# A change to a kernel

A Trainium2 kernel in Tile. Each change is traced through the code before it is run; then its result is given, and at the end why.

## The inputs

From the reference program:

~~~python
kernel_name = 'mk_xattn_seq_d4_seqx_r4_0c78a6'
~~~

The reference program's inputs, by name, type and shape:

~~~text
x: float32 [8, 256, 512]
ctx_2048: float32 [8, 256, 512]
mask_BxS2_bf1: bool [8, 256]
mask_Bx1xSxS2_ff0: float32 [8, 1, 256, 256]
L0_xattn_ln1_w: float32 [512]
L0_xattn_ln1_b: float32 [512]
L0_xattn_q_w: float32 [512, 512]
L0_xattn_q_b: float32 [512]
L0_xattn_k_w: float32 [512, 512]
L0_xattn_k_b: float32 [512]
L0_xattn_v_w: float32 [512, 512]
L0_xattn_v_b: float32 [512]
L0_xattn_cproj_w: float32 [512, 512]
L0_xattn_cproj_b: float32 [512]
L0_xattn_ln2_w: float32 [512]
L0_xattn_ln2_b: float32 [512]
L0_xattn_fc_w: float32 [512, 2048]
L0_xattn_fc_b: float32 [2048]
L0_xattn_proj_w: float32 [2048, 512]
L0_xattn_proj_b: float32 [512]
L1_xattn_w_q: float32 [512, 512]
L1_xattn_w_k: float32 [512, 512]
L1_xattn_w_v: float32 [512, 512]
L1_xattn_w_o: float32 [512, 512]
L1_xattn_alpha: float32 []
L2_xattn_Wq: float32 [512, 512]
L2_xattn_bq: float32 [512]
L2_xattn_Wk: float32 [512, 128]
L2_xattn_bk: float32 [128]
L2_xattn_Wv: float32 [512, 128]
L2_xattn_bv: float32 [128]
L2_xattn_Wo: float32 [512, 512]
L2_xattn_bo: float32 [512]
L2_xattn_gamma: float32 [512]
L2_xattn_beta: float32 [512]
L3_xattn_Wq: float32 [512, 512]
L3_xattn_Wk: float32 [512, 512]
L3_xattn_Wv: float32 [512, 512]
L3_xattn_Wo: float32 [512, 512]
L3_xattn_ln_gamma: float32 [512]
L3_xattn_ln_beta: float32 [512]
L3_xattn_gate: float32 [1]
~~~

## The kernel

This version passes the check below. Parts that the changes do not touch are left out, as marked.

~~~python
from contextlib import ExitStack
import concourse.bass as bass
import concourse.tile as tile
from concourse import mybir
from concourse.masks import make_identity
from concourse._compat import with_exitstack
F = mybir.dt.float32
R = mybir.dt.float32r
U8 = mybir.dt.uint8
AF = mybir.ActivationFunctionType
ALU = mybir.AluOpType
AX = mybir.AxisListType
PSUM = bass.MemoryType.PSUM
STAGE = 4
P = 128
D = 512
PASSES = ((0, 0), (0, 1), (1, 0))
MMUS = 1.0 / 2400.0
B0, B0E = 6.2, 9.0
B2, B3 = 13, 5.0
LEAD = 4
N3, NFA = 0, 4
PRIO = 100
BURST = 4000
EL2 = 18.0
GA, GC = 0.044715, 0.7978845608028654
COLS = [
    ("qb0", 4), ("kb0", 4), ("vb0", 4), ("l1w", 4), ("l1b", 4), ("l2w", 4), ("l2b", 4),
    ("fcb", 16), ("bq2", 4), ("bk2", 1), ("lng", 4), ("lnb", 4),
]
COFF = {}
_o = 0
for _n, _c in COLS:
    COFF[_n] = (_o, _c)
    _o += _c
NCOL = _o
ROWS = ["cproj_b", "proj_b", "bo2", "g2", "b2", "bv2r"]
WORDS = dict(a=2048, b=1024, c=512)
def S(s):
    o = []
    for p in s.split(","):
        k, r = p[0], p[1:].split("-")
        o += [f"{k}{i}" for i in range(int(r[0]), int(r[-1]) + 1)]
    return o
SMALL = dict(sm1=8, st6=4, negm=3, mhl3=3, mhl=2, mx=2, mT=3)
C0_SB = dict(wk="a0-1", wv="a6-7", wq="a8-9", xs="a2-5", x8="a10-11", stg="b0-2", nat="b3-6", vo="b7-8,b11",
             h="b9-10", xt="c0-3", bc="c4-5", m="c6-9")
A0_SB = dict(stack="a12-15", wc="a0-1", w8="a2-5", x8="a10-11", at="a6-7", stg="b3,b4,b6",
             P="b5,b0-2", V="b12,b11", vo="b7", nat="b8,b9", h="b10", hc="c0-3", xt="c4-7", pa="c8-9", bc="c10")
FA_SB = dict(fw="a8-9", pw="a2-3", gs="a4-5", ys="a10-11", stg="b3,b4,b6", hl="c0-3", hr="b7-8", xt="c0-3", x32="c4-7", bc="b9")
FF_SB = dict(fw="a8-9,a12-13", pw="a2-3,a14-15", gs="a4-5,a0-1", ys="a10-11", stg="b3,b4,b12,b1", hl="b10,b5",
             hr="b6,b11,b7,b8", xt="c0-1,c5-7,c9", bc="c10")
L_SB = dict(wq="a12-13", wo="a0-1", ws="a8-9,a2", x8="a4-5,a3", es="a6", cp="a7", at="a10-11", stack="a14-15",
            ks="b0,b1", P="b2,b6,b7", nat="b3,b4", h="b5,b10,b9,b8", am="b11,b12", nd="c0-1,c4", xt="c2", p1="c3",
            bc="c5-7", V="c8,c10,c9")
L3_SB = dict(L_SB, wk="a8-9", wv="a2,a7", x8="a4-5", st5="a3", vo="b3,b4", V="b11,b12",
             xt="c2", x32="c3,c9", pa="c8,c10")
ALLP = list(range(8))
PH_PS = dict(pp=[0, 1, 2], sm=[3, 4], st=[5, 6], av=[7])
@with_exitstack
def tile_xattn_stack(
    ctx: ExitStack,
    tc: tile.TileContext,
    x: bass.AP,
    ctxn: bass.AP,
    ctxT: bass.AP,
# ... lines 67 to 91 left out
):
    nc = tc.nc
    NTOK = x.shape[0]
    NB = NTOK // 256
    NG = NB // 2
    ctx.enter_context(nc.allow_non_contiguous_dma(reason="small strided loads"))
    const = ctx.enter_context(tc.tile_pool(name="const", bufs=1))
    pool = ctx.enter_context(tc.tile_pool(name="slots", bufs=1, reuse_waits="tile"))
    banks = ctx.enter_context(tc.tile_pool(name="banks", bufs=1, space=PSUM, reuse_waits="tile"))
    uid = [0]
    used = {}
    def nm(s):
        uid[0] += 1
        return f"{s}_{uid[0]}"
    class Phase:
        def __init__(self, sb, ps):
            self.sb = {k: S(v) for k, v in sb.items()}
            self.ps = ps
        def _next(self, ring):
            k = tuple(ring)
            used[k] = used.get(k, -1) + 1
            return ring[used[k] % len(ring)]
        def T(self, shape, dt, tag):
            shape = list(shape)
            if tag in SMALL:
                return pool.tile(shape, dt, tag=tag, bufs=SMALL[tag], name=nm(tag))
            s = self._next(self.sb[tag])
            words = WORDS[s[0]]
            t = pool.tile([P, words], dt, tag=s, bufs=1, name=nm(tag))
            n = 1
            for d in shape[1:]:
                n *= d
            assert n <= words, (tag, s, shape)
            t = t[: shape[0], :n]
            if len(shape) > 2:
                names = [f"d{i}" for i in range(1, len(shape))]
                t = t.rearrange(
                    f"p ({' '.join(names)}) -> p {' '.join(names)}", **{k: d for k, d in zip(names[1:], shape[2:])}
                )
            return t
        def T8(self, tag="x8"):
            t = self.T([P, 2, 2, 2, 256], R, tag)
            return [t[:, 0], t[:, 1]]
        def PS(self, tag):
            b = self._next(self.ps[tag])
            return banks.tile([P, D], F, tag=f"bank{b}", bufs=1, name=nm(tag))
    def dram(shape, name):
        return tc.dram_tile(shape, F, name=nm(name))
    def fp(ap):
        return ap.bitcast(F)
    ident = const.tile([P, P], F, name="ident")
    make_identity(nc, ident)
    ones32 = const.tile([P, 32], F, name="ones32")
    nc.gpsimd.memset(ones32, 1.0)
    mhalf = const.tile([P, 4], F, name="mhalf")
    nc.gpsimd.memset(mhalf, -0.5)
    def split(stg, w, scale=None, lo=None):
        lo = lo or nc.gpsimd
        if scale is None:
            nc.scalar.copy(w[:, 0], stg)
            lo.tensor_tensor(w[:, 1], stg, fp(w[:, 0]), ALU.subtract)
        else:
            nc.scalar.activation(w[:, 0], stg, AF.Copy, scale=scale)
            nc.vector.scalar_tensor_tensor(w[:, 1], stg, scale, fp(w[:, 0]), ALU.mult, ALU.subtract)
    def load_w(ph, src, tag, scale=None, lo=None, stag="stg"):
        ws = []
        v = src.rearrange("(i k p) n -> i p k n", k=2, p=P)
        n = src.shape[1]
        for i in range(v.shape[0]):
            stg = ph.T([P, 2, n], F, stag)
            nc.sync.dma_start(out=stg, in_=v[i])
            w = ph.T([P, 2, 2, n], R, tag)
            split(stg, w, scale, lo)
            ws.append(w)
        return ws
    def load_hl(ph, drs, tag):
        ws = []
        for d in drs:
            w = ph.T([P, 2, 2, D], R, tag)
            nc.sync.dma_start(out=fp(w), in_=d)
            ws.append(w)
        return ws
    def sel(ws, j, kc):
        return ws[kc // 2][:, j, kc % 2, :]
    def feat_mm(pt, ws, ft, xs, n=D):
# ... lines 177 to 188 left out
    def tok_mm(pt, xs, tt, ws, n=D):
        k = 0
        for kc in range(4):
            for xj, wj in PASSES:
                nc.tensor.matmul(
                    pt[:, :n],
                    lhsT=sel(xs, xj, kc)[:, tt * P : (tt + 1) * P],
                    rhs=sel(ws, wj, kc),
                    start=(k == 0),
                    stop=(k == 11),
                )
                k += 1
        return 12 * n * MMUS
    def run(gen):
        for _ in gen:
            pass
# ... lines 205 to 218 left out
    class Fillers:
        def __init__(self):
            self.q = []
            self.now = 0.0
            self.acc = 0.0
            self.step = 0
        def add(self, gen, hot=False):
            e = [gen, 0.0]
            if hot:
                self.q.insert(sum(1 for x in self.q if x[2]), e + [True])
            else:
                self.q.append(e + [False])
            return gen
        def tick(self, us, budget):
            self.now += us
            self.acc = min(self.acc + budget, 8.0)
            while self.acc > 0.0 and self.one():
                pass
        def one(self):
            for e in self.q:
                if e[1] <= self.now:
                    self.adv(e)
                    return True
            return False
        def adv(self, e):
            try:
                c = next(e[0])
            except StopIteration:
                self.q.remove(e)
                return
            if c < 0.0:
                e[1] = self.now - c
            else:
                self.now += c
                self.acc -= c
        def until(self, cond):
            n = 0
            while not cond():
                self.adv(self.q[0])
                n += 1
                assert n < 9000
        def drain(self):
            while self.q:
                if not self.one():
                    self.now = min(e[1] for e in self.q)
# ... lines 264 to 277 left out
    def to_feat(ph, tiles, w=None, b=None, tag="x8"):
        n = len(tiles)
        N = n * P
        m = 4 // n
        xs = ph.T8(tag) if n == 2 else [ph.T([P, 2, 2, N], R, tag) for _ in range(2)]
# ... lines 283 to 301 left out
        return xs
    def feat_out(ph, b, xs, wq, qd, biases):
        g, bb = divmod(b, 2)
        for f2 in range(2):
# ... lines 306 to 328 left out
        def free(self):
            free_h.append(self.slot)
    def load_pair(ph, src, tag="h"):
        if ph.sb[tag][0][0] == "b":
            t = ph.T([P, 2, D], F, tag)
            nc.sync.dma_start(out=t, in_=src)
            return [t[:, 0], t[:, 1]]
        ts = []
        for i in range(2):
            t = ph.T([P, D], F, tag)
            nc.sync.dma_start(out=t, in_=src[:, i])
            ts.append(t)
        return ts
    class Lazy:
        def __init__(self, ph):
            self.ph, self.t = ph, None
        def __getitem__(self, i):
            if self.t is None:
                self.t = self.ph.T8("at")
            return self.t[i]
    free_h = []
    def take_pair(ph, src):
        s = free_h.pop(0)
        t = pool.tile([P, WORDS[s[0]]], F, tag=s, bufs=1, name=nm("h"))[:, : 2 * D].rearrange("p (i d) -> p i d", i=2)
        nc.sync.dma_start(out=t, in_=src)
        r = Pair([t[:, 0], t[:, 1]])
        r.slot = s
        return r
    def nat_d(name):
        return [[dram([2, 2, P, 256], name) for _ in range(4)] for _ in range(NG)]
    xp = x.rearrange("(b i p) d -> b p i d", i=2, p=P)
    cp_ = ctxn.rearrange("(b i p) d -> b p i d", i=2, p=P)
    outp = out.rearrange("(b i p) d -> b p i d", i=2, p=P)
    hd = [dram([P, 2, D], "hd") for _ in range(NB)]
    h1d = [dram([P, 2, D], "h1d") for _ in range(NB)]
    h2d = [dram([P, 2, D], "h2d") for _ in range(NB)]
    k0d, q0d, k3d, q3d = (nat_d(n) for n in ("k0d", "q0d", "k3d", "q3d"))
    v0d = [dram([P, 2, D], "v0d") for _ in range(NB)]
    v3d = [dram([P, 2, D], "v3d") for _ in range(NB)]
    q2d = [[dram([2, 96, 4, 256], "q2d") for _ in range(2)] for _ in range(NB)]
    k2d = [dram([96, 4, 2, 256], "k2d") for _ in range(4)]
    avd = [[dram([P, D], "avd") for _ in range(4)] for _ in range(NB)]
    med = [dram([P, 2, 2, D], "med") for _ in range(2)]
    wkvd = dram([P, 2, 2, D], "wkvd")
    mnd = [dram([P, 2, 2, D], "mnd") for _ in range(2)]
    ph1 = Phase(C0_SB, dict(pp=ALLP))
    def load_ctx(ph, g):
        xs = []
        v = ctxT[:, g * D : (g + 1) * D].rearrange("(i k p) n -> i p k n", k=2, p=P)
        for i in range(2):
            stg = ph.T([P, 2, D], F, "stg")
            nc.sync.dma_start(out=stg, in_=v[i])
            t = ph.T([P, 2, 2, D], R, "xs")
            split(stg, t, None, nc.vector)
            xs.append(t)
        return xs
    wk = load_w(ph1, wk0, "wk")
    xs0 = load_ctx(ph1, 0)
    colst = const.tile([P, NCOL], F, name="colst")
    nc.sync.dma_start(out=colst, in_=cols_in)
    scal = const.tile([P, 2], F, name="scal")
# ... lines 390 to 394 left out
    mb0 = ph1.T([NB, 256], R, "m")
    nc.vector.tensor_scalar(mb0, mrow, 1.0, 2.0**100, ALU.subtract, ALU.mult)
    anyv = const.tile([NB, 1], F, name="anyv")
    nc.vector.tensor_reduce(anyv, mrow, AX.X, ALU.max)
    anyv_d = dram([NB, 1], "anyv_d")
    nc.sync.dma_start(out=anyv_d, in_=anyv)
    anyb = const.tile([P, NB], F, name="anyb")
    nc.sync.dma_start(out=anyb, in_=anyv_d.rearrange("b o -> o b").to_broadcast([P, NB]))
    mrow_d = dram([NB, 256], "mrow_d")
    nc.sync.dma_start(out=mrow_d, in_=mrow)
    mb0_d = dram([NB, 256], "mb0_d")
    nc.sync.dma_start(out=mb0_d, in_=fp(mb0))
    def cols(name):
        o, n = COFF[name]
        return colst[:, o : o + n]
    def col(name, i):
        return cols(name)[:, i : i + 1]
    def bcrow(ph, name):
        t = ph.T([P, D], F, "bc")
        i = ROWS.index(name)
        nc.sync.dma_start(out=t, in_=rows_in[i : i + 1, :].to_broadcast([P, D]))
        return t
    SC32 = 1.0 / 32.0**0.5
    qbs = const.tile([P, 4], F, name="qbs")
    nc.vector.tensor_scalar(qbs, cols("qb0"), SC32, None, ALU.mult)
    def values(ph, xs, tts, wv, vd):
        for kt in range(2):
            pt = ph.PS("pp")
            c = tok_mm(pt, xs, tts + kt, wv)
            V = ph.T([P, D], F, "vo")
            nc.scalar.copy(V, pt)
            nc.sync.dma_start(out=vd[:, kt], in_=V)
            yield c
    TR = 8 * 2 * P * MMUS
    class Features:
        def __init__(self, ph, src, w, bias, tag):
            self.__dict__.update(ph=ph, w=w, bias=bias)
            self.hs = load_pair(ph, src, tag)
        def make(self):
            layer_norm_tiles(self.ph, self.hs, 1e-5)
            return to_feat(self.ph, self.hs, self.w, self.bias)
    def kv0(g, xs):
        mbc = ph1.T([P, D], F, "bc")
        nc.sync.dma_start(
            out=mbc, in_=mrow_d.rearrange("b t -> (b t)")[g * D : (g + 1) * D].unsqueeze(0).to_broadcast([P, D])
        )
        for ft in range(4):
            pt = ph1.PS("pp")
            c = feat_mm(pt, wk, ft, xs)
            k32 = ph1.T([P, D], F, "xt")
            nc.vector.scalar_tensor_tensor(k32, pt, col("kb0", ft), mbc, ALU.add, ALU.mult)
            nat = ph1.T([P, 2, 2, 256], R, "nat")
            k3 = k32.rearrange("p (b t) -> p b t", b=2)
            nc.scalar.copy(nat[:, :, 0, :], k3)
            nc.gpsimd.tensor_tensor(nat[:, :, 1, :], k3, fp(nat[:, :, 0, :]), ALU.subtract)
            nc.sync.dma_start(
                out=k0d[g][ft].rearrange("b j p t -> p (b j) t"), in_=fp(nat.rearrange("p b j t -> p (b j) t"))
            )
            yield c
        for bb in range(2):
            yield from values(ph1, xs, 2 * bb, wv, v0d[2 * g + bb])
    wv = load_w(ph1, wv0, "wv")
    run(kv0(0, xs0))
    wq = load_w(ph1, wq0, "wq", scale=SC32)
# ... lines 459 to 466 left out
        def __init__(self, ts):
            self.ts = ts
            self.i = -1
        def next(self):
            self.i += 1
            return self.ts[self.i % len(self.ts)]
    def flat(t):
        return fp(t).rearrange("p h t -> p (h t)")
    class Burst:
        def __enter__(self):
            self.prev = None
            return self
        def __call__(self, o, lhsT, rhs, start, stop):
            def mm():
                self.prev = nc.tensor.matmul(
                    o, lhsT=lhsT, rhs=rhs, start=start, stop=stop, skip_group_check=True
                ).ins
            if self.prev is None:
                mm()
            else:
                with tc.issue_after(self.prev), tc.high_priority(BURST):
                    mm()
        def __exit__(self, *a):
            return False
    class Mha:
        NCH = 4
        US = 0.6
        ELAG = 2.0
        def __init__(self, ph, st, b, ft, qd, kd, vbias):
            self.__dict__.update(ph=ph, st=st, b=b, ft=ft, vbias=vbias)
            g, bb = divmod(b, 2)
            self.qv = qd[g][ft][bb].rearrange("j (d h) t -> (j d) (h t)", h=4)
            self.kv = kd[g][ft][bb].rearrange("j (d h) t -> (j d) (h t)", h=4)
        def load(self):
            b = self.b
            self.qs, self.ks = self.st.next(), self.st.next()
            qf, kf = flat(self.qs), flat(self.ks)
            nc.sync.dma_start(out=kf[0:32], in_=self.kv[0:32])
            nc.sync.dma_start(out=kf[32:96], in_=self.kv)
            nc.sync.dma_start(out=qf[0:64], in_=self.qv)
            nc.sync.dma_start(out=qf[64:96], in_=self.qv[0:32])
            nc.sync.dma_start(
                out=fp(self.ks)[96:97], in_=mb0_d[b : b + 1, :].unsqueeze(1).to_broadcast([1, 4, 256])
            )
        def A(self, h):
            ph, qs, ks = self.ph, self.qs, self.ks
            if h == 0:
                self.negm = ph.T([P, 8], F, "negm")
            pt = ph.PS("sm")
            for qt in range(2):
                nc.tensor.matmul(
                    pt[:, qt * 256 : (qt + 1) * 256],
                    lhsT=qs[0:97, h, qt * P : (qt + 1) * P],
                    rhs=ks[0:97, h, :],
                    start=True,
                    stop=True,
                )
            nc.vector.tensor_reduce(
                self.negm[:, 2 * h : 2 * h + 2], pt.rearrange("p (q k) -> p q k", q=2), AX.X, ALU.max, negate=True
            )
            if h == 3:
                m = self.mhl = ph.T([P, 2, 8], R, "mhl3")
                nc.gpsimd.tensor_copy(m[:, 0], self.negm)
                nc.gpsimd.tensor_tensor(m[:, 1], self.negm, fp(m[:, 0]), ALU.subtract)
        def B(self):
            ph = self.ph
            mp = ph.PS("pp")
            nc.tensor.transpose(mp[0:16, 0:P], fp(self.mhl.rearrange("p j c -> p (j c)")), ident)
            mT = ph.T([32, P], R, "mT")[0:16]
            nc.scalar.copy(mT, mp[0:16, 0:P])
            nc.sync.dma_start(out=flat(self.qs)[97:99], in_=fp(mT))
        def C(self, h):
            ph, qs, ks = self.ph, self.qs, self.ks
            if h == 0:
                self.av = ph.PS("av")
            if h % 2 == 0:
                self.prev = self.p if h else None
                self.p = ph.T([P, 2, 2, 256], F, "P")
            pt = ph.PS("st")
            for kt in range(2):
                nc.tensor.matmul(
                    pt[:, kt * 256 : (kt + 1) * 256],
                    lhsT=ks[0:99, h, kt * P : (kt + 1) * P],
                    rhs=qs[0:99, h, :],
                    start=True,
                    stop=True,
                )
            nc.scalar.activation(self.p[:, h % 2].rearrange("p k t -> p (k t)"), pt, AF.Exp)
            if h == 2:
                self.AV(0, self.prev)
        def AV(self, hp, p):
            ph, av = self.ph, self.av
            pa = ph.T([P, 2, 256], F, "pa")
            nc.gpsimd.tensor_tensor(pa, p[:, :, 0, :], p[:, :, 1, :], ALU.add)
            with Burst() as mm:
                for hh in range(2):
                    h = 2 * hp + hh
                    mm(av[32 * h : 32 * h + 32, 256:512], ones32, pa[:, hh, :], True, False)
                for kt in range(2):
                    for hh in range(2):
                        h = 2 * hp + hh
                        mm(
                            av[32 * h : 32 * h + 32, 0:256],
                            self.V[:, kt, (self.ft * 4 + h) * 32 : (self.ft * 4 + h + 1) * 32],
                            p[:, hh, kt, :],
                            False,
                            kt == 1,
                        )
        def D(self):
            self.AV(1, self.p)
            ph, av, ft = self.ph, self.av, self.ft
            rc = ph.T([P, 2, 256], F, "xt")
            r, o = rc[:, 0], rc[:, 1]
            if self.ph is ph2 and tanh_table[0]:
                nc.vector.reciprocal(r, av[:, 256:512])
            else:
                nc.scalar.activation(r, av[:, 256:512], AF.Ln)
                nc.scalar.activation(r, r, AF.Exp, scale=-1.0)
            nc.vector.tensor_tensor(o, av[:, 0:256], r, ALU.mult)
            hi, lo = self.at[ft // 2][:, 0, ft % 2, :], self.at[ft // 2][:, 1, ft % 2, :]
            if self.vbias is None:
                nc.scalar.copy(hi, o)
                nc.gpsimd.tensor_tensor(lo, o, fp(hi), ALU.subtract)
            else:
                bias = col(self.vbias, ft)
                nc.scalar.activation(hi, o, AF.Identity, bias=bias)
                nc.vector.scalar_tensor_tensor(lo, o, bias, fp(hi), ALU.add, ALU.subtract)
        def E(self):
            pass
    def pipeline(units, before, after, budget):
        n, lag = len(units), 2
        late = []
        for t in range(n + lag + 1):
# ... lines 600 to 603 left out
            if t + 1 < n:
                before(t + 1)
                units[t + 1].load()
            u = units[t] if t < n else None
            w = units[t - 1] if 0 <= t - 1 < n else None
            v = units[t - lag] if 0 <= t - lag < n else None
            nch = max(z.NCH for z in (u, v) if z) if (u or v) else 4
            for i in range(nch):
                us = 0.0
# ... lines 613 to 627 left out
        for _, e in late:
# ... lines 629 to 631 left out
    ph2 = Phase(A0_SB, PH_PS)
    tg = const.tile([P, 1], F, name="tg")
    nc.scalar.activation(tg, scal[:, 1:2], AF.Tanh)
    tc.keep_in_program_order(nc.scalar.preload_act_table_set("natural_log_exp_and_others"))
    def stacks(ph, tag, n):
        o = []
        for _ in range(n):
            t = ph.T([P, 2, 4, 256], R, tag)
            o += [t[:, 0], t[:, 1]]
        return o
# ... lines 642 to 644 left out
    def proj(ph, b, at, wo, tiles, out_tile):
        for tt in range(2):
            pt = ph.PS("pp")
            c = tok_mm(pt, at, tt, wo)
            out_tile(b, tt, pt, tiles[tt])
            yield c
    def a0_in(b):
        ts = load_pair(ph2, xp[b])
        for t in ts:
            nc.gpsimd.tensor_tensor(t, t, cb, ALU.add)
        return ts
    def a0_out(b, tt, pt, t):
        nc.vector.tensor_tensor(t, pt, t, ALU.add)
        nc.sync.dma_start(out=hd[b][:, tt], in_=t)
        done0[0] += tt
    def fold(ph, wa, wb, dr):
        for jc in range(4):
            pt = ph.PS("pp")
            c = feat_mm(pt, wa, jc, wb)
            nat = ph.T([P, 2, D], R, "nat")
            nc.scalar.copy(nat[:, 0], pt)
            nc.vector.tensor_tensor(nat[:, 1], pt, fp(nat[:, 0]), ALU.subtract)
            nc.sync.dma_start(out=dr[jc // 2][:, :, jc % 2, :], in_=fp(nat))
            yield c
    done0, kv0n, tanh_table = [0], [False], [False]
    q0n = [2]
    l3w = {}
    def l0_x(b):
        return Features(ph2, xp[b], "l1w", "l1b", "hc")
    def l3_x(b):
        return Features(ph2, cp_[b], "lng", "lnb", "hc")
    def a0_fill():
# ... lines 677 to 702 left out
        tc.keep_in_program_order(nc.scalar.preload_act_table_set("exp_and_others"))
        tanh_table[0] = True
        yield from ff.start()
        yield from ff.steps(NFA)
    def fold_all():
        for i, src in enumerate((w2k, w2v)):
            for k, t in enumerate(load_w(ph2, src, "w8")):
                nc.sync.dma_start(out=wkvd[:, i, k], in_=fp(t.rearrange("p j k n -> p (j k n)")))
        wa, wb = load_w(ph2, w1k, "w8"), load_w(ph2, w1q, "w8")
        yield 0.0
        yield from fold(ph2, wa, wb, med)
        wa, wb = load_w(ph2, w1v, "w8"), load_w(ph2, w1oT, "w8")
        yield from fold(ph2, wa, wb, mnd)
    units0 = [Mha(ph2, Ring(st0), b, ft, q0d, k0d, "vb0") for b in range(NB) for ft in range(4)]
    for u in units0:
        u.st = units0[0].st
    wcs, res = {}, {}
    def a0_before(t):
        b = t // 4
        fill.until(lambda: q0n[0] >= min((t + 3) // 4 + 1, NB))
        if t == 2:
            fill.until(lambda: kv0n[0])
        if t == 4:
            wcs["w"] = load_w(ph2, wc0, "wc")
        if t % 4 == 0:
            fill.until(lambda: done0[0] >= b - 1)
            V = ph2.T([P, 2, D], F, "V")
            nc.sync.dma_start(out=V, in_=v0d[b])
            at = Lazy(ph2)
            for ft in range(4):
                units0[t + ft].__dict__.update(V=V, at=at)
    def a0_after(t):
        if t % 4 == 1:
            res[t // 4] = a0_in(t // 4)
        if t % 4 == 3:
            fill.add(proj(ph2, t // 4, units0[t].at, wcs["w"], res[t // 4], a0_out), hot=True)
    ph3 = Phase(FF_SB, dict(pp=ALLP))
    class FeedForward:
        def __init__(self):
            self.ph = Phase(FA_SB, PH_PS)
            self.n = 0
            self.fc = 0
            self.w = {}
        def load_h(self, g, tag):
            return load_pair(self.ph, hd[2 * g], tag) + load_pair(self.ph, hd[2 * g + 1], tag)
        def feats(self, hs):
            return to_feat(self.ph, layer_norm_tiles(self.ph, hs, 1e-5), "l2w", "l2b", tag="ys")
        def load(self, n):
            if n < 4 * NG:
                j = n % 4
                self.w[n] = (
                    load_w(self.ph, wfc[:, j * D : (j + 1) * D], "fw", lo=nc.gpsimd),
                    load_w(self.ph, wpr[j * D : (j + 1) * D, :], "pw", lo=nc.vector),
                )
        def start(self):
            self.pb = bcrow(self.ph, "proj_b")
            self.load(0)
            self.ys = self.feats(self.load_h(0, "hl"))
            yield 4 * TR
        def steps(self, m):
            for _ in range(m):
# ... lines 764 to 799 left out
                for tt in range(4):
# ... lines 801 to 806 left out
                    if more and tt == 1:
                        self.ys = to_feat(self.ph, nxt, "l2w", "l2b", tag="ys")
                    if tt == 3:
                        self.n = n + 1
                    yield c
    ff = FeedForward()
    cb = bcrow(ph2, "cproj_b")
    fill.add(a0_fill())
    pipeline(units0, a0_before, a0_after, lambda t: B0 if 2 <= t < len(units0) else B0E)
    fill.drain()
    ff.ph = ph3
    run(ff.steps((4 * NG if STAGE == 1 else 4 * NG - 1) - ff.n))
    if STAGE == 1:
        return
    ph3.ps = PH_PS
    free_h += S(L_SB["h"])
    ph5, ph6 = Phase(L_SB, PH_PS), Phase(L3_SB, PH_PS)
    bq25 = const.tile([P, 4], F, name="bq25")
    nc.gpsimd.tensor_scalar(bq25, cols("bq2"), 0.25, None, ALU.mult)
    w2od = dram([D, D], "w2od")
    for x_ in range(2):
        nc.sync.dma_start(
            out=w2od.rearrange("(c r x) n -> x c r n", r=16, x=2)[x_],
            in_=w2o.rearrange("(c x r) n -> x c r n", x=2, r=16)[x_],
        )
    zero = ph5.T([96, 2048], F, "ws")
    nc.gpsimd.memset(zero, 0.0)
    for t in k2d:
        nc.sync.dma_start(out=t.rearrange("r f u t -> r (f u t)"), in_=zero)
    class Context:
        def __init__(self, b):
            self.b = b
        def load(self):
            b = self.b
            self.we = load_hl(ph5, med, "ws")
            self.xs = ph5.T8()
            stg = ph5.T([P, 2, 2, 256], F, "nat")
            nc.sync.dma_start(
                out=stg.rearrange("p i k n -> p (i k) n"),
                in_=ctxT[:, b * 256 : (b + 1) * 256].rearrange("(i p) n -> p i n", p=P),
            )
            for i in range(2):
                split(stg[:, i], self.xs[i])
            (w,) = load_hl(ph5, [wkvd], "ws")
            w = w.rearrange("p i s (j k n) -> p (i s) j k n", j=2, k=2)
            self.wk = [w[:, 0], w[:, 1]]
            self.wv = [w[:, 2], w[:, 3]]
        def scores_side(self):
            es = ph5.T([P, 2, 2, 2, 256], R, "es")
            self.es = [es[:, 0], es[:, 1]]
            for i in range(2):
                pt = ph5.PS("pp")
                for k in range(2):
                    c = feat_mm(pt[:, k * 256 : (k + 1) * 256], self.we, 2 * i + k, self.xs, n=256)
                p3 = pt.rearrange("p (k t) -> p k t", k=2)
                nc.scalar.copy(self.es[i][:, 0], p3)
                nc.vector.tensor_tensor(self.es[i][:, 1], p3, fp(self.es[i][:, 0]), ALU.subtract)
                yield 2 * c
            self.wn = load_hl(ph5, mnd, "ws")
        def kv(self):
            b, xs = self.b, self.xs
            pt = ph5.PS("pp")
            c = feat_mm(pt, self.wk, 0, xs, n=256)
            nat = ph5.T([P, 2, 2, 256], R, "nat")
            hi, lo = nat[:, 0, 0, :], nat[:, 0, 1, :]
            nc.scalar.activation(hi, pt[:, 0:256], AF.Identity, bias=col("bk2", 0))
            nc.vector.scalar_tensor_tensor(lo, pt[:, 0:256], col("bk2", 0), fp(hi), ALU.add, ALU.subtract)
            for s, j in enumerate((0, 0, 1)):
                for u in range(2):
                    r = 32 * s + 16 * u
                    nc.sync.dma_start(
                        out=k2d[b % 4][r : r + 16, :, u, :].rearrange("d f t -> (d f) t"),
                        in_=fp(nat[64 * u : 64 * u + 64, 0, j]),
                    )
            yield c
            pt = ph5.PS("pp")
            for kt in range(2):
                c = tok_mm(pt[:, kt * P : (kt + 1) * P], xs, kt, self.wv, n=P)
            self.vo = ph5.T([P, 2, 8, 32], F, "V")
            nc.gpsimd.memset(self.vo[:, :, :, 16:32], 1.0)
            for kt in range(2):
                nc.vector.tensor_tensor(
                    self.vo[:, kt, :, 0:16],
                    pt[:, kt * P : (kt + 1) * P].rearrange("p (v d) -> p v d", d=16),
                    bvr.rearrange("p (v d) -> p v d", d=16),
                    ALU.add,
                )
            yield 2 * c
        def rows(self, kt):
            if kt == 0:
                self.cp = ph5.T([P, 2, 2, D], R, "cp")
            pt = ph5.PS("pp")
            c = tok_mm(pt, self.xs, kt, self.wn)
            nc.scalar.copy(self.cp[:, 0, kt, :], pt)
            nc.vector.tensor_tensor(self.cp[:, 1, kt, :], pt, fp(self.cp[:, 0, kt, :]), ALU.subtract)
            yield c
    class L1:
        def __init__(self, b):
            self.b = b
        def load(self):
            self.hs = hts[self.b] = take_pair(ph5, h1d[self.b])
        def features(self):
            self.xs = to_feat(ph5, self.hs)
# ... lines 910 to 973 left out
    POOL_ADDS = ((0, 1), (1, 1), (2, 1))
    class Gqa:
        NCH = 4
        US = 0.8
        ELAG = EL2
        def __init__(self, st, kst, b, ft):
            self.__dict__.update(ph=ph5, st=st, kst=kst, b=b, ft=ft)
        def load(self):
            self.qs, self.ks = self.st.next(), self.kst.next()
            b, (f2, i) = self.b, divmod(self.ft, 2)
            nc.sync.dma_start(out=flat(self.qs)[0:96], in_=q2d[b][f2][i].rearrange("r h t -> r (h t)"))
            nc.sync.dma_start(out=fp(self.ks)[0:96], in_=k2d[b % 4][:, self.ft])
# ... lines 986 to 1018 left out
        def B(self):
            ph = self.ph
            mp = ph.PS("pp")
            nc.tensor.transpose(mp[0:32, 0:P], fp(self.mhl.rearrange("p u j c -> p (u j c)")), ident)
            mT = ph.T([32, P], R, "mT")
            nc.scalar.copy(mT, mp[0:32, 0:P])
            nc.sync.dma_start(out=flat(self.qs)[96:100], in_=fp(mT))
        def C(self, i):
            ph = self.ph
            hp, u = divmod(i, 2)
            if i == 0:
                self.av = ph.PS("av")
                self.ps = []
            p = ph.T([P, 2, 2, 256], F, "P")
            for kt in range(2):
                pt = ph.PS("st")
                nc.tensor.matmul(
                    pt,
                    lhsT=self.ks[0:100, u, kt * P : (kt + 1) * P],
                    rhs=self.qs[0:100, 2 * hp : 2 * hp + 2, :].rearrange("p h t -> p (h t)"),
                    start=True,
                    stop=True,
                )
                am = self.amT[:, kt, :].unsqueeze(1).to_broadcast([P, 2, 256])
                p3 = pt.rearrange("p (h t) -> p h t", h=2)
                if (i, kt) in POOL_ADDS:
                    nc.scalar.copy(p[:, kt], p3)
                    last["pool"] = nc.gpsimd.tensor_tensor(p[:, kt], p[:, kt], am, ALU.add).ins
                else:
                    nc.vector.tensor_tensor(p[:, kt], p3, am, ALU.add)
            pf = p.rearrange("p k h t -> p (k h t)")
            last["act"] = nc.scalar.activation(pf, pf, AF.Exp).ins
            self.ps.append(p)
            if i == 2:
                self.AV(0)
        def AV(self, hp):
            with Burst() as mm:
                for kt in range(2):
                    for u in (1, 0):
                        g = 2 * u + hp
                        mm(
                            self.av[32 * g : 32 * g + 32, :],
                            self.vo[:, kt, 2 * self.ft + u, :],
                            self.ps[2 * hp + u][:, kt].rearrange("p h t -> p (h t)"),
                            kt == 0,
                            kt == 1,
                        )
        def D(self):
            self.AV(1)
            ph = self.ph
            b, ft = self.b, self.ft
            avs = ph.T([P, D], F, "xt")
            nc.scalar.copy(avs, self.av)
            nc.sync.dma_start(out=avd[b][ft], in_=avs)
            self.nd = ph.T([P, 2, 256], F, "nd")
            dv = avd[b][ft].rearrange("(g n r) (x t) -> n g r x t", g=4, n=2, x=2)
            for n in range(2):
                nc.sync.dma_start(out=self.nd[:, n, :], in_=dv[n])
        def E(self):
            with tc.issue_after(last["act"]), tc.issue_after(last["pool"]):
                self.E_()
        def E_(self):
            nd, ft = self.nd, self.ft
            nc.scalar.activation(nd[:, 1, :], nd[:, 1, :], AF.Ln)
            nc.scalar.activation(nd[:, 1, :], nd[:, 1, :], AF.Exp, scale=-1.0)
            nc.gpsimd.tensor_tensor(nd[:, 0, :], nd[:, 0, :], nd[:, 1, :], ALU.mult)
            hi, lo = self.at[ft // 2][:, 0, ft % 2, :], self.at[ft // 2][:, 1, ft % 2, :]
            nc.gpsimd.tensor_copy(hi, nd[:, 0, :])
            nc.gpsimd.tensor_tensor(lo, nd[:, 0, :], fp(hi), ALU.subtract)
# ... lines 1088 to 1098 left out
        for kt in range(2):
# ... lines 1100 to 1137 left out
    def l3_fill():
        free_h.append("a6")
        w = dict(
            q=load_w(ph6, w3qT, "wq", scale=SC32, stag="nat"),
            k=load_w(ph6, w3kT, "wk", stag="nat"),
            v=load_w(ph6, w3vT, "wv", stag="nat"),
        )
        nq, nk = 0, N3
        def multiply(job):
            kind, b, xs = job
            if kind == "q":
                yield from feat_out(ph6, b, xs, w["q"], q3d, None)
                ready[0] += 1
            else:
                yield from feat_out(ph6, b, xs, w["k"], k3d, None)
                yield from values(ph6, xs, 0, w["v"], v3d[b])
                k3n[0] += 1
        made = loaded = None
        while True:
            job = None
            if nq < NB and nq in posted and (nq <= nk or nk == NB):
                job = ("q", nq, take_pair(ph6, h2d[nq]))
                nq += 1
            elif nk < NB and nk <= nq + 3:
                job = ("k", nk, take_pair(ph6, cp_[nk]))
                nk += 1
            if not (job or made or loaded):
                if nq == nk == NB:
                    return
                yield -1.0
                continue
            nxt = None
            if loaded:
                kind, b, hs = loaded
                if kind == "k":
                    layer_norm_tiles(ph6, hs, 1e-5)
                nxt = (kind, b, to_feat(ph6, hs, *(("lng", "lnb") if kind == "k" else ())))
                hs.free()
                yield 2 * TR
            if made:
                yield from multiply(made)
            made, loaded = nxt, job
# ... lines 1180 to 1186 left out
        ys = layer_norm_tiles(ph5, hb, 1e-6)
# ... lines 1188 to 1195 left out
    gco = const.tile([P, NB], F, name="gco")
# ... lines 1197 to 1199 left out
    def a3_out(b, tt, pt, t):
        nc.vector.scalar_tensor_tensor(t, pt, gco[:, b : b + 1], t, ALU.mult, ALU.add)
        nc.sync.dma_start(out=outp[b][:, tt], in_=t)
        if tt:
            res[b].free()
    n2 = 4 * NB
    bvr = const.tile([P, P], F, name="bvr")
    nc.sync.dma_start(out=bvr, in_=rows_in[5:6, 0:P].to_broadcast([P, P]))
    fill.add(mix(ff.steps(1), l12_fill()))
    fill.until(lambda: ff.n == 4 * NG)
    tc.keep_in_program_order(nc.scalar.preload_act_table_set("natural_log_exp_and_others"))
    st = stacks(ph5, "stack", 2)
    kst = [ph5.T([P, 4, 256], R, "ks") for _ in range(2)]
    one = const.tile([4, 256], F, name="one")
    nc.gpsimd.memset(one, 1.0)
    for t in kst:
        nc.gpsimd.memset(fp(t), 0.0)
        for i in range(4):
            u = i % 2
            nc.sync.dma_start(out=fp(t)[96 + 2 * u : 98 + 2 * u, i, :], in_=one[0:2])
    for t in st:
        nc.gpsimd.memset(fp(t[96:P]), 0.0)
    ring2 = Ring(st)
    ringk = Ring([t[:, 2 * i : 2 * i + 2] for t in kst for i in range(2)])
    ring3 = Ring([])
    units = [Gqa(ring2, ringk, b, ft) for b in range(NB) for ft in range(4)]
    units += [Mha(ph6, ring3, b, ft, q3d, k3d, None) for b in range(NB) for ft in range(4)]
    def before2(t):
        if t % 4:
            return
        b = t // 4
        fill.until(lambda: ready[0] > b)
        if b == NB - 1:
            fill.add(l3_fill())
        if b == 0:
            wts["o2"] = load_w(ph5, w2od, "wo", stag="nat")
        m = ph5.T([P, 2, 2, 256], F, "am")
        am, amT = m[:, 0], m[:, 1]
        nc.sync.dma_start(out=am, in_=amask[b].rearrange("(q p) k -> p q k", p=P))
        nc.sync.dma_start(out=amT, in_=amaskT[b].rearrange("(q p) k -> p q k", p=P))
        at = Lazy(ph5)
        for ft in range(4):
            units[t + ft].__dict__.update(am=am, amT=amT, vo=vos[b], at=at)
    def before3(t):
        b, ft = divmod(t - n2, 4)
        if b == 0:
            if ft == 0:
                ring3.ts = stacks(ph6, "st5", 1) + [st[0], st[1], kst[0], st[2], st[3], kst[1]]
            for t_ in ring3.ts[2 * ft : 2 * ft + 2]:
                nc.gpsimd.memset(fp(t_[96:P]), 1.0)
        if ft == 0:
            fill.until(lambda: ready[0] > NB + b and k3n[0] > b)
            V = ph6.T([P, 2, D], F, "V")
            nc.sync.dma_start(out=V, in_=v3d[b])
            at = Lazy(ph5)
            for i in range(4):
                units[t + i].__dict__.update(V=V, at=at)
    def after(t):
        b = (t % n2) // 4
        if t >= n2 and t % 4 == 1:
            res[b] = take_pair(ph6, h2d[b])
        if t % 4 == 3:
            if t < n2:
                fill.add(l2_post(b, units[t].at), hot=True)
            else:
                fill.until(lambda: "o3" in wts)
                fill.add(proj(ph5, b, units[t].at, wts["o3"], res[b], a3_out), hot=True)
    pipeline(
        units,
        lambda t: before2(t) if t < n2 else before3(t),
        after,
        lambda t: B2 if t < n2 else B3,
    )
    fill.drain()
_OUTS = [((8, 256, 512), "float32")]
# ... lines 1275 to 1277 left out
    def c(a):
        return np.ascontiguousarray(a)
    def headw(w):
        return c(w.reshape(512, 4, 4, 32).transpose(0, 1, 3, 2).reshape(512, 512))
    def vcol(v, n):
        return v.reshape(n, 128).T
    def headv(v):
        return v.reshape(4, 4, 32).transpose(0, 2, 1).reshape(4, 128).T
# ... lines 1286 to 1307 left out
    am = g["mask_Bx1xSxS2_ff0"].reshape(nb, 256, 256)
# ... lines 1309 to 1339 left out
def kernel(**inputs):
# ... lines 1341 to 1348 left out
    for name, a in _layout(inputs).items():
        arrays[f"in_{name}_dram"] = a
        args.append(
            nc.dram_tensor(f"in_{name}_dram", a.shape, _mybir.dt.from_np(a.dtype), kind="ExternalInput").ap()
        )
    ntok = shape[0] * shape[1]
    args.append(nc.dram_tensor("out_0_dram", (ntok, shape[2]), _mybir.dt.float32, kind="ExternalOutput").ap())
# ... lines 1356 to 1360 left out
~~~

## The check

Each version is built for the chip and then run in the instruction-level simulator with its race detector on. The run must end, and the outputs must be finite and agree with the reference within bounds. A version can fail by a data race, a semaphore race, a deadlock, NaN or inf, wrong values, a read of memory that it has not written, or a refusal by the build. The simulator fills memory that was never written with NaN and refuses most reads of bytes that still belong to an earlier tile. Tile gives a tile its slot at its first write; tiles of one tag take their slots in the order in which the code first writes them, while other ready work may be reordered; a deadlock over slots is found when the kernel is built. The race detector takes semaphore waits and drains, with what follows from them, as order. Queue order serves between TensorE's matmuls and transposes, except in the row-tile case below; on another engine it does not order a compute instruction's write after an earlier compute instruction's read, whatever the distance. It also counts as data races, when nothing orders them, two engines on one PSUM bank and 32-partition quadrant, reads included; two matmuls from different row tiles of one tiling mode into one bank and quadrant; and two Pool instructions in which different Q7 cores both read or both write the same 16 partitions, the cores being counted from each operand's start partition. A wait on an engine's compute instruction covers its earlier compute instructions. Most reads of SBUF or PSUM bytes last written under another tensor's name are refused, padding included.

## Change 1, to the kernel above

~~~diff
--- before.py
+++ after.py
@@ -35,7 +35,7 @@
     _o += _c
 NCOL = _o
 ROWS = ["cproj_b", "proj_b", "bo2", "g2", "b2", "bv2r"]
-WORDS = dict(a=2048, b=1024, c=512)
+WORDS = dict(a=2048, b=1024, c=512, v=1536)
 def S(s):
     o = []
     for p in s.split(","):
@@ -43,18 +43,18 @@
         o += [f"{k}{i}" for i in range(int(r[0]), int(r[-1]) + 1)]
     return o
 SMALL = dict(sm1=8, st6=4, negm=3, mhl3=3, mhl=2, mx=2, mT=3)
-C0_SB = dict(wk="a0-1", wv="a6-7", wq="a8-9", xs="a2-5", x8="a10-11", stg="b0-2", nat="b3-6", vo="b7-8,b11",
-             h="b9-10", xt="c0-3", bc="c4-5", m="c6-9")
+C0_SB = dict(wk="a0-1", wv="a6-7", wq="a8-9", xs="a2-5", x8="a10-11", stg="b0-2", nat="b3-6", vo="b7-8,v0",
+             h="b9-10", xt="c0-3", bc="c4-5", m="c6-8")
 A0_SB = dict(stack="a12-15", wc="a0-1", w8="a2-5", x8="a10-11", at="a6-7", stg="b3,b4,b6",
-             P="b5,b0-2", V="b12,b11", vo="b7", nat="b8,b9", h="b10", hc="c0-3", xt="c4-7", pa="c8-9", bc="c10")
+             P="b5,b0-2", V="v0-1", vo="b7", nat="b8,b9", h="b10", hc="c0-3", xt="c4-7", bc="c8")
 FA_SB = dict(fw="a8-9", pw="a2-3", gs="a4-5", ys="a10-11", stg="b3,b4,b6", hl="c0-3", hr="b7-8", xt="c0-3", x32="c4-7", bc="b9")
-FF_SB = dict(fw="a8-9,a12-13", pw="a2-3,a14-15", gs="a4-5,a0-1", ys="a10-11", stg="b3,b4,b12,b1", hl="b10,b5",
-             hr="b6,b11,b7,b8", xt="c0-1,c5-7,c9", bc="c10")
+FF_SB = dict(fw="a8-9,a12-13", pw="a2-3,a14-15", gs="a4-5,a0-1", ys="a10-11", stg="b3,b4,v1,b1", hl="b10,b5",
+             hr="b6,v0,b7,b8", xt="c0-1,c4-7", bc="c8")
 L_SB = dict(wq="a12-13", wo="a0-1", ws="a8-9,a2", x8="a4-5,a3", es="a6", cp="a7", at="a10-11", stack="a14-15",
-            ks="b0,b1", P="b2,b6,b7", nat="b3,b4", h="b5,b10,b9,b8", am="b11,b12", nd="c0-1,c4", xt="c2", p1="c3",
-            bc="c5-7", V="c8,c10,c9")
-L3_SB = dict(L_SB, wk="a8-9", wv="a2,a7", x8="a4-5", st5="a3", vo="b3,b4", V="b11,b12",
-             xt="c2", x32="c3,c9", pa="c8,c10")
+            ks="b0,b1", P="b2,b6,b7", nat="b3,b4", h="b5,b10,b9,b8", nd="c0-1,c4", xt="c2", p1="c3",
+            bc="c5-7", V="c8", am="v0-1")
+L3_SB = dict(L_SB, wk="a8-9", wv="a2,a7", x8="a4-5", st5="a3", vo="b3,b4", V="v0-1",
+             xt="c2", x32="c3,c8")
 ALLP = list(range(8))
 PH_PS = dict(pp=[0, 1, 2], sm=[3, 4], st=[5, 6], av=[7])
 @with_exitstack
@@ -141,8 +141,6 @@
         return ap.bitcast(F)
     ident = const.tile([P, P], F, name="ident")
     make_identity(nc, ident)
-    ones32 = const.tile([P, 32], F, name="ones32")
-    nc.gpsimd.memset(ones32, 1.0)
     mhalf = const.tile([P, 4], F, name="mhalf")
     nc.gpsimd.memset(mhalf, -0.5)
     def split(stg, w, scale=None, lo=None):
@@ -363,8 +361,8 @@
     h1d = [dram([P, 2, D], "h1d") for _ in range(NB)]
     h2d = [dram([P, 2, D], "h2d") for _ in range(NB)]
     k0d, q0d, k3d, q3d = (nat_d(n) for n in ("k0d", "q0d", "k3d", "q3d"))
-    v0d = [dram([P, 2, D], "v0d") for _ in range(NB)]
-    v3d = [dram([P, 2, D], "v3d") for _ in range(NB)]
+    v0d = [dram([P, 2, 768], "v0d") for _ in range(NB)]
+    v3d = [dram([P, 2, 768], "v3d") for _ in range(NB)]
     q2d = [[dram([2, 96, 4, 256], "q2d") for _ in range(2)] for _ in range(NB)]
     k2d = [dram([96, 4, 2, 256], "k2d") for _ in range(4)]
     avd = [[dram([P, D], "avd") for _ in range(4)] for _ in range(NB)]
@@ -421,9 +419,10 @@
         for kt in range(2):
             pt = ph.PS("pp")
             c = tok_mm(pt, xs, tts + kt, wv)
-            V = ph.T([P, D], F, "vo")
-            nc.scalar.copy(V, pt)
-            nc.sync.dma_start(out=vd[:, kt], in_=V)
+            V = ph.T([P, 8, 3, 32], F, "vo")
+            nc.gpsimd.memset(V[:, :, 1, :], 1.0)
+            nc.scalar.copy(V[:, :, 0:3:2, :], pt.rearrange("p (v x d) -> p v x d", x=2, d=32))
+            nc.sync.dma_start(out=vd[:, kt], in_=V.rearrange("p v x d -> p (v x d)"))
             yield c
     TR = 8 * 2 * P * MMUS
     class Features:
@@ -535,12 +534,13 @@
             mT = ph.T([32, P], R, "mT")[0:16]
             nc.scalar.copy(mT, mp[0:16, 0:P])
             nc.sync.dma_start(out=flat(self.qs)[97:99], in_=fp(mT))
-        def C(self, h):
+        def C(self, i):
             ph, qs, ks = self.ph, self.qs, self.ks
-            if h == 0:
+            h = (0, 2, 1, 3)[i]
+            if i == 0:
                 self.av = ph.PS("av")
-            if h % 2 == 0:
-                self.prev = self.p if h else None
+            if i % 2 == 0:
+                self.prev = self.p if i else None
                 self.p = ph.T([P, 2, 2, 256], F, "P")
             pt = ph.PS("st")
             for kt in range(2):
@@ -551,25 +551,19 @@
                     start=True,
                     stop=True,
                 )
-            nc.scalar.activation(self.p[:, h % 2].rearrange("p k t -> p (k t)"), pt, AF.Exp)
-            if h == 2:
+            nc.scalar.activation(self.p[:, i % 2].rearrange("p k t -> p (k t)"), pt, AF.Exp)
+            if i == 2:
                 self.AV(0, self.prev)
-        def AV(self, hp, p):
-            ph, av = self.ph, self.av
-            pa = ph.T([P, 2, 256], F, "pa")
-            nc.gpsimd.tensor_tensor(pa, p[:, :, 0, :], p[:, :, 1, :], ALU.add)
+        def AV(self, x, p):
+            v = 192 * self.ft + 32 * x
             with Burst() as mm:
-                for hh in range(2):
-                    h = 2 * hp + hh
-                    mm(av[32 * h : 32 * h + 32, 256:512], ones32, pa[:, hh, :], True, False)
                 for kt in range(2):
-                    for hh in range(2):
-                        h = 2 * hp + hh
+                    for hh in (1, 0):
                         mm(
-                            av[32 * h : 32 * h + 32, 0:256],
-                            self.V[:, kt, (self.ft * 4 + h) * 32 : (self.ft * 4 + h + 1) * 32],
+                            self.av[64 * hh : 64 * hh + 64, 256 * x : 256 * x + 256],
+                            self.V[:, kt, v + 96 * hh : v + 96 * hh + 64],
                             p[:, hh, kt, :],
-                            False,
+                            kt == 0,
                             kt == 1,
                         )
         def D(self):
@@ -577,12 +571,22 @@
             ph, av, ft = self.ph, self.av, self.ft
             rc = ph.T([P, 2, 256], F, "xt")
             r, o = rc[:, 0], rc[:, 1]
-            if self.ph is ph2 and tanh_table[0]:
-                nc.vector.reciprocal(r, av[:, 256:512])
+            tanh = self.ph is ph2 and tanh_table[0]
+            for h in range(4):
+                x = h % 2
+                s = 32 * (h ^ 1)
+                nc.scalar.activation(
+                    r[32 * h : 32 * h + 32],
+                    av[s : s + 32, 256 * x : 256 * x + 256],
+                    AF.Copy if tanh else AF.Ln,
+                )
+            if tanh:
+                nc.vector.reciprocal(r, r)
             else:
-                nc.scalar.activation(r, av[:, 256:512], AF.Ln)
                 nc.scalar.activation(r, r, AF.Exp, scale=-1.0)
-            nc.vector.tensor_tensor(o, av[:, 0:256], r, ALU.mult)
+            for h in range(4):
+                x, g = h % 2, slice(32 * h, 32 * h + 32)
+                nc.vector.tensor_tensor(o[g], av[g, 256 * x : 256 * x + 256], r[g], ALU.mult)
             hi, lo = self.at[ft // 2][:, 0, ft % 2, :], self.at[ft // 2][:, 1, ft % 2, :]
             if self.vbias is None:
                 nc.scalar.copy(hi, o)
@@ -726,7 +730,7 @@
             wcs["w"] = load_w(ph2, wc0, "wc")
         if t % 4 == 0:
             fill.until(lambda: done0[0] >= b - 1)
-            V = ph2.T([P, 2, D], F, "V")
+            V = ph2.T([P, 2, 768], F, "V")
             nc.sync.dma_start(out=V, in_=v0d[b])
             at = Lazy(ph2)
             for ft in range(4):
@@ -833,6 +837,7 @@
     nc.gpsimd.memset(zero, 0.0)
     for t in k2d:
         nc.sync.dma_start(out=t.rearrange("r f u t -> r (f u t)"), in_=zero)
+    keep = []
     class Context:
         def __init__(self, b):
             self.b = b
@@ -882,7 +887,11 @@
             pt = ph5.PS("pp")
             for kt in range(2):
                 c = tok_mm(pt[:, kt * P : (kt + 1) * P], xs, kt, self.wv, n=P)
-            self.vo = ph5.T([P, 2, 8, 32], F, "V")
+            if not keep:
+                keep.extend(ph5.T([P, 1536], F, "am") for _ in range(2))
+                keep.append(ph5.T([P, D], F, "V"))
+            vo = keep[b % 3][:, 1024:] if b % 3 < 2 else keep[2]
+            self.vo = vo.rearrange("p (k v d) -> p k v d", k=2, v=8)
             nc.gpsimd.memset(self.vo[:, :, :, 16:32], 1.0)
             for kt in range(2):
                 nc.vector.tensor_tensor(
@@ -1233,7 +1242,7 @@
             fill.add(l3_fill())
         if b == 0:
             wts["o2"] = load_w(ph5, w2od, "wo", stag="nat")
-        m = ph5.T([P, 2, 2, 256], F, "am")
+        m = keep[b % 2][:, 0:1024].rearrange("p (i k n) -> p i k n", i=2, k=2)
         am, amT = m[:, 0], m[:, 1]
         nc.sync.dma_start(out=am, in_=amask[b].rearrange("(q p) k -> p q k", p=P))
         nc.sync.dma_start(out=amT, in_=amaskT[b].rearrange("(q p) k -> p q k", p=P))
@@ -1249,7 +1258,7 @@
                 nc.gpsimd.memset(fp(t_[96:P]), 1.0)
         if ft == 0:
             fill.until(lambda: ready[0] > NB + b and k3n[0] > b)
-            V = ph6.T([P, 2, D], F, "V")
+            V = ph6.T([P, 2, 768], F, "V")
             nc.sync.dma_start(out=V, in_=v3d[b])
             at = Lazy(ph5)
             for i in range(4):
~~~

### Trace

1. The hunks in order.
 - `WORDS` gains `v=1536`.
 - The tables drop b11, b12, c9 and c10 and add v0, v1. C0 `vo` becomes `b7-8,v0` and `m` becomes `c6-8`. A0 `V` goes from `b12,b11` to `v0-1`. FF `stg` takes v1 and `hr` takes v0. L `am` is v0-1 and `V` is c8. L3 `V` is v0-1, and `pa` goes.
 - `ones32` goes. `v0d` and `v3d` widen to 768.
 - `values` writes V, ones, V in groups of 96.
 - `C` visits heads 0,2,1,3. `AV` uses 64-column weights. `D` reads denominators across quadrants.
 - V loads become 1536 words.
 - `keep` holds two v tiles and one c tile for `vo` and the masks.

2. Space. Before: 16×8 + 13×4 + 11×2 = 202 KiB per partition. After: 16×8 + 11×4 + 2×6 + 9×2 = 128+44+12+18 = 202 KiB. `ones32` gives back 128 bytes. No growth, so no refusal here.

3. Does the packed V match `AV`? `V[:, :, 0:3:2, :]` takes blocks 0 and 2 of each group, so head 2v sits at 96v, ones at 96v+32 and head 2v+1 at 96v+64. The middle block is filled by `nc.gpsimd.memset(V[:, :, 1, :], 1.0)`, in SBUF, which Pool may write. Copy and memset together cover all 768 words before the DMA. For ft=0, x=0, hh=0 the columns are 0:64, that is V0 then ones. With hh=1 they are 96:160, V2 then ones. For x=1 they are 32:96 (ones, V1) and 128:192 (ones, V3). For ft=3, x=1, hh=1 they are 704:768, the last words. Indices close.

4. Does `C` pair with it? `i`=0,1 fills `p` with heads 0 and 2, and `i`=2,3 with heads 1 and 3. `AV(0, self.prev)` at i=2 has heads 0,2 and `AV(1, self.p)` has 1,3. That agrees with step 3.

5. `D`: h=0 reads s=32, columns 0:256, the sum of head 0. h=1 reads s=0, columns 256:512. h=2 reads s=96, x=0. h=3 reads s=64, x=1. Numerators at 32h, column half h%2, match step 3. Each DVE product has one PSUM and one SBUF input on the same quadrant, which is legal. The ACT reads start and end on quadrant boundaries; whether input and output may start in different quadrants the Trainium skill does not forbid, since each operand carries its own start address.

6. Do the start flags destroy a sum? By the Trainium skill's PSUM page, the first matmul clears bits over the whole bank in the quadrants written. hh=1 clears quadrants 2-3 and hh=0 clears 0-1, so neither touches the other. `AV(1)` clears bits for x=0 too, but by then both kt of `AV(0)` have been issued: its matmuls come earlier in the code and write the same tile. Only bits go, not data. Contraction is over 128 partitions, so there is a single row tile. ACT and PE on bank 7 are serialized by bank within a tensor. No fault found.

7. Slots, phase A0. Formerly the first V, for b=0, took b12, which C0 never names; b11, shared with C0 `vo`, came second, at t=4. Now the first V takes v0, which C0 `vo` names. Are there still `vo` tiles of `kv0` to come, in code order, after that V?
 - Only `run(kv0(0, xs0))` is printed before the pipeline.
 - `kv0n` starts `[False]`, and `if t == 2: fill.until(lambda: kv0n[0])` advances the filler until it is set. `a0_fill` is left out, as are lines 459-466. The printed gate shows k and v work still pending at t=2. `wc` on a0-1, the slots of C0 `wk`, is loaded only at t=4, which agrees.
 - `kv0` is tied to `ph1`, so its `vo` ring is b7, b8, v0. kv0(0) uses b7, b8, v0, b7; the next tiles are b8, v0, b7, b8, v0 and so on.

8. Follow the v0 queue. `a0_before(0)` needs `q0n[0] >= 1`, already 2, and `done0[0] >= -1`, so no filler runs first. V for b=0 is written to v0. Then kv0 of a later group asks for v0 as one of its `vo` tiles. That tile cannot be placed until V is released, after unit 3's `AV(1)`.

9. Can unit 3 finish without that `vo` tile? Unit 0's `D` writes `at`, on a6-7. Those slots belong to C0 `wv`, released only after the last `tok_mm(pt, xs, tts + kt, wv)`. The blocked `vo` holds its `pt` bank, because `nc.scalar.copy` has nowhere to write. Later pp tiles come round to that bank and cannot be placed. A unit's `B` takes a pp tile too, so a unit of batch 0 likely waits for that bank, and with av on the only bank 7 unit 3 never reads V. The likely cycle is v0, pp bank, a unit's `B`, av, V, v0. Slots within a tag are granted in code order, so the scheduler cannot turn it round. With b12 first there was no such edge.

10. `keep`. It is taken at the first `Context.kv`, inside `mix(ff.steps(1), l12_fill())`, while FF `hr` may still ask for v0; earlier the masks came after `ff.n == 4 * NG`. Lines in `steps`, `mix` and `l12_fill` are left out, so this is only a second possible cycle of the same kind. The `vo` and mask column ranges in a keep tile, 1024: and 0:1024, do not overlap. L3's V takes v0 after the last reads of batch 6 and v1 after batch 7, which end in order.

11. `m` on c6-8: `mb0` and `mrow` are seen, the other lines are hidden; three slots hold at least those two and one more.

12. Weighing. The attention arithmetic, flags and operands close. The met-first fault is the reordered V ring: V for batch 0 sits on a slot that `kv0` still needs, and V cannot be released without `kv0`. It rests on remaining `kv0` groups running in the filler, which the `kv0n` gate supports though the filler itself is unseen. The forecast is a deadlock over slots, found at the build.

Verdict before the run: it deadlocks (chance of passing: 24 in 100).

### Result

The version deadlocked.

~~~text
DeadlockException: Deadlock detected!
Tile V_1511_7466 (needed by I-8299, InstMemset from kernel.py::895) is waiting for a slot of tag 'c8' of pool 'slots' (bufs=1); all of that tag's slots are held by bc_291_977.
Tile h_524_2177 (needed by I-2178, InstDMACopy from kernel.py::332) is waiting for a slot of tag 'b10' of pool 'slots' (bufs=1); all of that tag's slots are held by h_412_1565.
Tile V_597_2577 (needed by I-2578, InstDMACopy from kernel.py::734) is waiting for a slot of tag 'v1' of pool 'slots' (bufs=1); all of that tag's slots are held by V_375_1377.
Tile vo_317_1136 (needed by I-1137, InstMemset from kernel.py::423) is waiting for a slot of tag 'v0' of pool 'slots' (bufs=1); all of that tag's slots are held by V_292_979.
Tile hc_353_1270 (needed by I-1271, InstDMACopy from kernel.py::337) is waiting for a slot of tag 'c0' of pool 'slots' (bufs=1); all of that tag's slots are held by hc_320_1157.
Tile hc_354_1272 (needed by I-1273, InstDMACopy from kernel.py::337) is waiting for a slot of tag 'c1' of pool 'slots' (bufs=1); all of that tag's slots are held by hc_321_1159.
Tile hc_393_1464 (needed by I-1465, InstDMACopy from kernel.py::337) is waiting for a slot of tag 'c2' of pool 'slots' (bufs=1); all of that tag's slots are held by hc_322_1161.
Tile hc_394_1466 (needed by I-1467, InstDMACopy from kernel.py::337) is waiting for a slot of tag 'c3' of pool 'slots' (bufs=1); all of that tag's slots are held by hc_323_1163.
Tile pp_331_1188 (needed by I-1189, InstMatmult from kernel.py::285) is waiting for a slot of tag 'bank0' of pool 'banks' (bufs=1); all of that tag's slots are held by pp_316_1123.
Tile stg_633_2726 (needed by I-2727, InstDMACopy from kernel.py::160) is waiting for a slot of tag 'b4' of pool 'slots' (bufs=1); all of that tag's slots are held by stg_627_2711.
Tile stg_667_2899 (needed by I-2900, InstDMACopy from kernel.py::160) is waiting for a slot of tag 'b6' of pool 'slots' (bufs=1); all of that tag's slots are held by stg_629_2716.
[cut]
~~~

## Trying a fix

Step 8 and step 9's hold on a pp bank found it: vo_317 waits for v0, held by V_292, while pp_331 waits behind pp_316; the message is cut. A0 `V` must start on v1. FF `hr` and `stg` risk step 10's likely cycle with `keep`, so they need b2 and b0.

~~~diff
--- before.py
+++ after.py
@@ -47,8 +47,8 @@
              h="b9-10", xt="c0-3", bc="c4-5", m="c6-8")
 A0_SB = dict(stack="a12-15", wc="a0-1", w8="a2-5", x8="a10-11", at="a6-7", stg="b3,b4,b6",
-             P="b5,b0-2", V="v0-1", vo="b7", nat="b8,b9", h="b10", hc="c0-3", xt="c4-7", bc="c8")
+             P="b5,b0-2", V="v1,v0", vo="b7", nat="b8,b9", h="b10", hc="c0-3", xt="c4-7", bc="c8")
 FA_SB = dict(fw="a8-9", pw="a2-3", gs="a4-5", ys="a10-11", stg="b3,b4,b6", hl="c0-3", hr="b7-8", xt="c0-3", x32="c4-7", bc="b9")
-FF_SB = dict(fw="a8-9,a12-13", pw="a2-3,a14-15", gs="a4-5,a0-1", ys="a10-11", stg="b3,b4,v1,b1", hl="b10,b5",
-             hr="b6,v0,b7,b8", xt="c0-1,c4-7", bc="c8")
+FF_SB = dict(fw="a8-9,a12-13", pw="a2-3,a14-15", gs="a4-5,a0-1", ys="a10-11", stg="b3,b4,b0,b1", hl="b10,b5",
+             hr="b6,b2,b7,b8", xt="c0-1,c4-7", bc="c8")
 L_SB = dict(wq="a12-13", wo="a0-1", ws="a8-9,a2", x8="a4-5,a3", es="a6", cp="a7", at="a10-11", stack="a14-15",
             ks="b0,b1", P="b2,b6,b7", nat="b3,b4", h="b5,b10,b9,b8", nd="c0-1,c4", xt="c2", p1="c3",
~~~

V for batch 0 lands on v1, which C0 never names; v0 is asked for at t=4, after the `kv0n` gate has seen every C0 `vo`. FF then leaves v0 and v1 alone, and b0 and b2 return to L only after `ff.n == 4 * NG`. No space is added. The risk left is c8, which `keep` shares with `bc`, and hidden lines of the fillers; a pass is likelier than not. Chance of passing: 74 in 100.

The patched version passed the check.

The run confirms that the build no longer deadlocks and that the outputs pass; the patched version was not run on a chip. The patch cures the fault by slot order and keeps the packed V and `keep`. The `hr` and `stg` hunks guess at left-out FF and filler lines; no run tested them alone, so "they need b2 and b0" is not proven. That `kv0n` "has seen every C0 `vo`" also rests on left-out lines.

## Why change 1 failed

The rule, from the check's text: tiles of one tag are first written in code order, and Tile gives each its slot at that write. A later phase's tile therefore keeps a shared slot, until its own release, from an earlier phase's tile that the code writes after it. The build deadlocks where that release in turn depends on the waiting tile.

The kernel before was protected by `V="b12,b11"`: b12 was not in `C0_SB`, and b11, shared with `vo`, came second, at `t == 4`, after the `kv0n` gate.

On a chip. The build stops while the instructions are being ordered, so no program exists and nothing reaches a chip.

The trace in hindsight. The forecast of the trace was right. Step 7, comparing b12-then-b11 with v0-then-v1, decided it, and step 8 named the queue on v0. Recounted: 128+44+12+18 = 202 KiB; kv0(0) takes b7, b8, v0, b7, so the next tiles are b8, v0.

Steps 7 and 8 rested on left-out lines of `a0_fill`; the message settles that `vo` tiles remained after the first V. Step 9's route through a unit's `B` is not printed in the message, while its hold on a pp bank is. Step 10's second cycle was never seen: the patched version moves FF off v0 and v1 in the same run that reorders V, so that run does not show whether the cycle existed.

To carry over. When a change alters which slots two phases with overlapping work share, or the order in which a ring takes them, check each shared slot that the later phase takes while the earlier phase still has tiles to write there. Then check whether the holder's release depends on one of those tiles.
